# Staging of the split q/k parts through a DRAM buffer, and replication into q_rows/k_rows by halves of eight heads

A Trainium2 kernel in raw Bass, reviewed for correctness before it was run.

## The reference

~~~python
import numpy as np
import jax
import jax.numpy as jnp
def _softmax(x, axis=-1):
    return jax.nn.softmax(x, axis=axis)
def _gelu(x):
    return jax.nn.gelu(x, approximate=True)
def _silu(x):
    return jax.nn.silu(x)
def _sigmoid(x):
    return jax.nn.sigmoid(x)
def _layernorm(x, axis=-1, eps=1e-05):
    m = jnp.mean(x, axis=axis, keepdims=True)
    v = jnp.var(x, axis=axis, keepdims=True)
    return (x - m) / jnp.sqrt(v + eps)
def _scatter_add(tgt, idx, src, axis=0):
    return tgt.at[idx].add(src)
def _segment_sum(src, seg, n):
    return jax.ops.segment_sum(src, seg, n)
kernel_name = 'mk_adaln_d1_jaxref_r4_b8a0bd'
def setup_inputs(seed: int=0):
    np.random.seed(seed)
    _w = jnp.asarray
    def _L0_attn_setup():
        import jax, jax.numpy as jnp
        import numpy as np
        N_EMBD = 256
        N_HEADS = 16
        HEAD_DIM = N_EMBD // N_HEADS
        NUM_BUCKETS = 32
        MAX_DISTANCE = 64
        def _relative_position_bucket(relative_position):
            rp = jnp.maximum(-relative_position, 0)
            max_exact = NUM_BUCKETS // 2
            is_small = rp < max_exact
            rp_f = jnp.maximum(rp, 1).astype(jnp.float32)
            large = max_exact + (jnp.log(rp_f / max_exact) / np.log(MAX_DISTANCE / max_exact) * (NUM_BUCKETS - max_exact)).astype(jnp.int32)
            large = jnp.minimum(large, NUM_BUCKETS - 1)
            return jnp.where(is_small, rp, large)
        key = jax.random.key(seed)
        ks = jax.random.split(key, 10)
        B, S = (2, 512)
        std = 1.0 / np.sqrt(N_EMBD)
        inp = {'hidden_states': jax.random.normal(ks[0], (B, S, N_EMBD), dtype=jnp.float32), 'Wq': jax.random.normal(ks[1], (N_EMBD, N_EMBD), dtype=jnp.float32) * std, 'bq': jnp.zeros((N_EMBD,), jnp.float32), 'Wk': jax.random.normal(ks[2], (N_EMBD, N_EMBD), dtype=jnp.float32) * std, 'bk': jnp.zeros((N_EMBD,), jnp.float32), 'Wv': jax.random.normal(ks[3], (N_EMBD, N_EMBD), dtype=jnp.float32) * std, 'bv': jnp.zeros((N_EMBD,), jnp.float32), 'Wo': jax.random.normal(ks[4], (N_EMBD, N_EMBD), dtype=jnp.float32) * std, 'bo': jnp.zeros((N_EMBD,), jnp.float32), 'rel_bias': jax.random.normal(ks[5], (NUM_BUCKETS, N_HEADS), dtype=jnp.float32) * 0.1}
        return inp
    _L0_attn_in = _L0_attn_setup()
    def _L0_ffn_setup():
        import jax, jax.numpy as jnp
        import numpy as np
        BLOCK = 16
        _GRID = jnp.array([0.0, 0.5, 1.0, 1.5, 2.0, 3.0, 4.0, 6.0], dtype=jnp.float32)
        _MID = jnp.array([0.25, 0.75, 1.25, 1.75, 2.5, 3.5, 5.0], dtype=jnp.float32)
        def fp4_quant_dequant(x):
            shape = x.shape
            xb = x.reshape(shape[:-1] + (shape[-1] // BLOCK, BLOCK))
            scale = jnp.max(jnp.abs(xb), axis=-1, keepdims=True) / 6.0
            scale = jnp.maximum(scale, jnp.float32(1e-12))
            xn = xb / scale
            idx = jnp.searchsorted(_MID, jnp.abs(xn))
            q = _GRID[idx] * jnp.sign(xn) * scale
            return q.reshape(shape)
        def fp4_linear(x, w):
            xq = fp4_quant_dequant(x)
            wq = fp4_quant_dequant(w)
            return jnp.einsum('bsk,nk->bsn', xq, wq)
        key = jax.random.key(seed)
        k1, k2, k3, k4 = jax.random.split(key, 4)
        H, I = (256, 704)
        x = jax.random.normal(k1, (4, 1024, H), dtype=jnp.float32)
        w_gate = jax.random.normal(k2, (I, H), dtype=jnp.float32) * 0.02
        w_up = jax.random.normal(k3, (I, H), dtype=jnp.float32) * 0.02
        w_down = jax.random.normal(k4, (H, I), dtype=jnp.float32) * 0.02
        return {'x': x, 'w_gate': w_gate, 'w_up': w_up, 'w_down': w_down}
    _L0_ffn_in = _L0_ffn_setup()
    _L0_c = _w((lambda *s: np.random.randn(*s).astype(np.float32) * 0.05)(32, 256))
    _L0_wmod = _w((lambda *s: np.random.randn(*s).astype(np.float32) * 0.05)(256, 6 * 256) * 256 ** (-0.5))
    _d = {'L0_attn_hidden_states': _L0_attn_in['hidden_states'], 'L0_attn_Wq': _L0_attn_in['Wq'], 'L0_attn_bq': _L0_attn_in['bq'], 'L0_attn_Wk': _L0_attn_in['Wk'], 'L0_attn_bk': _L0_attn_in['bk'], 'L0_attn_Wv': _L0_attn_in['Wv'], 'L0_attn_bv': _L0_attn_in['bv'], 'L0_attn_Wo': _L0_attn_in['Wo'], 'L0_attn_bo': _L0_attn_in['bo'], 'L0_attn_rel_bias': _L0_attn_in['rel_bias'], 'L0_ffn_w_gate': _L0_ffn_in['w_gate'], 'L0_ffn_w_up': _L0_ffn_in['w_up'], 'L0_ffn_w_down': _L0_ffn_in['w_down'], 'L0_c': _L0_c, 'L0_wmod': _L0_wmod}
    _x0 = _d['L0_attn_hidden_states']
    _d['L0_attn_hidden_states'] = jax.random.normal(jax.random.fold_in(jax.random.key(seed), 1), (32, 512, 256), dtype=_x0.dtype)
    del _x0
    return _d
def reference(L0_attn_hidden_states, L0_attn_Wq, L0_attn_bq, L0_attn_Wk, L0_attn_bk, L0_attn_Wv, L0_attn_bv, L0_attn_Wo, L0_attn_bo, L0_attn_rel_bias, L0_ffn_w_gate, L0_ffn_w_up, L0_ffn_w_down, L0_c, L0_wmod):
    def _L0_attn_ref(hidden_states, Wq, bq, Wk, bk, Wv, bv, Wo, bo, rel_bias):
        import jax, jax.numpy as jnp
        import numpy as np
        N_EMBD = 256
        N_HEADS = 16
        HEAD_DIM = N_EMBD // N_HEADS
        NUM_BUCKETS = 32
        MAX_DISTANCE = 64
        def _relative_position_bucket(relative_position):
            rp = jnp.maximum(-relative_position, 0)
            max_exact = NUM_BUCKETS // 2
            is_small = rp < max_exact
            rp_f = jnp.maximum(rp, 1).astype(jnp.float32)
            large = max_exact + (jnp.log(rp_f / max_exact) / np.log(MAX_DISTANCE / max_exact) * (NUM_BUCKETS - max_exact)).astype(jnp.int32)
            large = jnp.minimum(large, NUM_BUCKETS - 1)
            return jnp.where(is_small, rp, large)
        B, S, _ = hidden_states.shape
        def shape(x):
            return x.reshape(B, S, N_HEADS, HEAD_DIM).transpose(0, 2, 1, 3)
        scale = 1.0 / np.sqrt(HEAD_DIM)
        q = shape(hidden_states @ Wq + bq)
        k = shape(hidden_states @ Wk + bk)
        v = shape(hidden_states @ Wv + bv)
        scores = jnp.einsum('bhqd,bhkd->bhqk', q * scale, k)
        ctx = jnp.arange(S)[:, None]
        mem = jnp.arange(S)[None, :]
        bucket = _relative_position_bucket(mem - ctx)
        position_bias = rel_bias[bucket].transpose(2, 0, 1)[None]
        scores = scores + position_bias * 8.0
        attn = jax.nn.softmax(scores.astype(jnp.float32), axis=-1).astype(scores.dtype)
        ctx_out = jnp.einsum('bhqk,bhkd->bhqd', attn, v)
        ctx_out = ctx_out.transpose(0, 2, 1, 3).reshape(B, S, N_EMBD)
        return ctx_out @ Wo + bo
    def _L0_ffn_ref(x, w_gate, w_up, w_down):
        import jax, jax.numpy as jnp
        import numpy as np
        BLOCK = 16
        _GRID = jnp.array([0.0, 0.5, 1.0, 1.5, 2.0, 3.0, 4.0, 6.0], dtype=jnp.float32)
        _MID = jnp.array([0.25, 0.75, 1.25, 1.75, 2.5, 3.5, 5.0], dtype=jnp.float32)
        def fp4_quant_dequant(x):
            shape = x.shape
            xb = x.reshape(shape[:-1] + (shape[-1] // BLOCK, BLOCK))
            scale = jnp.max(jnp.abs(xb), axis=-1, keepdims=True) / 6.0
            scale = jnp.maximum(scale, jnp.float32(1e-12))
            xn = xb / scale
            idx = jnp.searchsorted(_MID, jnp.abs(xn))
            q = _GRID[idx] * jnp.sign(xn) * scale
            return q.reshape(shape)
        def fp4_linear(x, w):
            xq = fp4_quant_dequant(x)
            wq = fp4_quant_dequant(w)
            return jnp.einsum('bsk,nk->bsn', xq, wq)
        gate = fp4_linear(x, w_gate)
        y = fp4_linear(x, w_up)
        h = jax.nn.silu(gate) * y
        return fp4_linear(h, w_down)
    x = L0_attn_hidden_states
    mod = (_silu(L0_c) @ L0_wmod).reshape(L0_c.shape[0], 6, 1, -1)
    sa, ca, ga, sb, cb, gb = (mod[:, 0], mod[:, 1], mod[:, 2], mod[:, 3], mod[:, 4], mod[:, 5])
    ga = (2 * (ga >= 0) - 1) * jnp.maximum(jnp.abs(ga), 0.25)
    gb = (2 * (gb >= 0) - 1) * jnp.maximum(jnp.abs(gb), 0.25)
    h = _layernorm(x, axis=-1) * (1 + ca) + sa
    x = x + ga * _L0_attn_ref(h, L0_attn_Wq, L0_attn_bq, L0_attn_Wk, L0_attn_bk, L0_attn_Wv, L0_attn_bv, L0_attn_Wo, L0_attn_bo, L0_attn_rel_bias)
    h = _layernorm(x, axis=-1) * (1 + cb) + sb
    x = x + gb * _L0_ffn_ref(h, L0_ffn_w_gate, L0_ffn_w_up, L0_ffn_w_down)
    return x
_drawn_inputs = setup_inputs
def setup_inputs(seed=0):
    import zlib
    import numpy as np
    out = dict(_drawn_inputs(seed))
    spreads = {'L0_attn_bq': (0.0, 0.8),
     'L0_attn_bk': (0.0, 0.8),
     'L0_attn_bv': (0.0, 0.315),
     'L0_attn_bo': (0.0, 0.331)}
    factors = {'L0_attn_rel_bias': 4.441,
     'L0_ffn_w_gate': 8.0,
     'L0_ffn_w_up': 7.898,
     'L0_ffn_w_down': 7.878}
    for name, (base, spread) in spreads.items():
        noise = np.random.default_rng([zlib.crc32(name.encode()), seed]).standard_normal(out[name].shape)
        drawn = base * np.exp(spread * noise) if base else spread * noise
        out[name] = jnp.asarray(drawn.astype(out[name].dtype))
    for name, factor in factors.items():
        out[name] = (out[name] * factor).astype(out[name].dtype)
    return out
~~~

## The kernel before

This version passed the check below.

Parts that the change does not touch are left out, as marked.

~~~python
from contextlib import ExitStack
from functools import lru_cache
import numpy as np
import concourse.bass as bass
from concourse import mybir
F32 = mybir.dt.float32
BF16 = mybir.dt.bfloat16
F16 = mybir.dt.float16
I32 = mybir.dt.int32
ALU = mybir.AluOpType
ACT = mybir.ActivationFunctionType
AX = mybir.AxisListType
P = 128
B, S, D = 32, 512, 256
H, HD = 16, 16
FF = 704
NT = S // P
DT = D // P
FT = -(-FF // P)
FR = FF - (FT - 1) * P
BLK = 16
BUCKETS, MAX_DIST = 32, 64
HALF = 64
NU = S // HALF
TERMS_Q = (0, 1, 2, 0, 1, 0)
TERMS_K = (0, 0, 0, 1, 1, 2)
ROWS_QK = 16 * len(TERMS_Q)
ROW_MAX = ROWS_QK + 3 * NU
MAGIC = 1.5 * 2.0 ** 22
EXPONENT = 0x7F800000
EPS = 1e-5
VW = HD + 1
CHUNK = 256
CHUNKS = [(c, min(CHUNK, FF - c)) for c in range(0, FF, CHUNK)]
G4 = 4
C_ID, C_JLO, C_JHI, C_J2, C_IND, C_E, C_S0, C_S31, C_M = 0, 128, 256, 384, 512, 1024, 1536, 1664, 1792
C_W = C_M + 2 * NU + 4
def bucket_of(d):
# ... lines 39 to 69 left out
class Steps:
    def __init__(self, sem, names):
        self.sem, self.names = sem, names.split()
    def value(self, unit, name):
        return unit * len(self.names) + (self.names.index(name) + 1)
def wait(eng, sem, value):
    if not (isinstance(value, int) and value <= 0):
        eng.wait_ge(sem, value)
def after(eng, steps, unit, name):
    wait(eng, steps.sem, steps.value(unit, name))
def job_table():
    jobs = []
# ... lines 82 to 107 left out
JOBS = job_table()
FIRST, LAST = -2, B + 1
LOOP = (2, B - 2)
# ... lines 111 to 121 left out
TILEWISE = ("ctxT", "wo", "xqT", "g0", "g1", "g2", "hT0", "hT1", "down")
# ... lines 123 to 129 left out
class Iteration:
    def __init__(self, pair, par, steady):
        self.pair, self.par, self.steady, self.n = pair, par, steady, pair * 2 + par
    def fresh(self, eng, s):
# ... lines 134 to 137 left out
        return Iteration(eng.snap(copy, min_val=LOOP[0] // 2, max_val=LOOP[1] // 2 - 1), self.par, True)
    def has(self, shift):
        return self.steady or 0 <= self.n + shift < B
    def has_tile(self, s, lag):
        return self.steady or 0 <= NT * (self.n - 1) + s // 4 - 1 - lag < B * NT
    def tile(self, s, lag):
        return self.n * NT + (s // 4 - 1 - lag - NT)
    def half(self, shift):
        return self.pair + (self.par + shift) // 2
    def has_job(self, s, kind):
# ... lines 148 to 155 left out
    def two_before(self, s, kind):
        at = [(t, k) for t, _, k in JOBS].index((s, kind))
        if self.steady:
            t, _, k = JOBS[at - 2]
            return (self.n - 1 if at < 2 else self.n), t, k
        past = [(m, t, k) for m in range(self.n - 2, self.n + 1) for i, (t, _, k) in enumerate(JOBS)
                if (m < self.n or i < at) and m >= FIRST and has_job(k, m, t)]
        return past[-2] if len(past) > 1 else None
def iterations(eng, emit):
    for n in range(FIRST, LOOP[0]):
        emit(Iteration(n // 2, n % 2, False))
    with eng.Fori(LOOP[0] // 2, LOOP[1] // 2) as pair:
        emit(Iteration(pair, 0, True))
        emit(Iteration(pair, 1, True))
    for n in range(LOOP[1], LAST + 1):
        emit(Iteration(n // 2, n % 2, False))
def build(nc, x, wq, wk, wv, wo, bq, bk, bv, bo, rel, wg, wu, wd, c_t, wmod, cst, rows_dram, band_dram, out):
    with ExitStack() as ctx:
        def sb(name, shape, dt=F32):
            return ctx.enter_context(nc.sbuf_tensor(name, shape, dt))
        def sem(name):
            return ctx.enter_context(nc.semaphore(name))
        q_rows = [sb(f"q_rows{i}", [P, H, S], BF16) for i in range(2)]
        k_rows = [sb(f"k_rows{i}", [P, H, S], BF16) for i in range(2)]
        probs = sb("probs", [P, 2, G4, S])
        parts = sb("parts", [P, 2, 3, DT, S], BF16)
        proj = sb("proj", [P, 2, S])
        h_t = sb("h_t", [P, DT, S])
        values = sb("values", [P, 2, NT, H * VW + 32 - VW])
        x_in = sb("x_in", [P, NT, D])
# ... lines 186 to 222 left out
        ps_s = ctx.enter_context(nc.psum_tensor("ps_s", [P, 3, S], F32))
        ps_m = ctx.enter_context(nc.psum_tensor("ps_m", [P, 2, S], F32))
        ps_o = ctx.enter_context(nc.psum_tensor("ps_o", [P, S], F32))
        ps_x = ctx.enter_context(nc.psum_tensor("ps_x", [P, 2, S], F32))
        loaded, loaded2 = sem("weights_loaded"), sem("rows_loaded")
        setup_stored = sem("setup_stored")
        su_pe, su_act, su_dve, su_pool = sem("setup_pe"), sem("setup_act"), sem("setup_dve"), sem("setup_pool")
        x_loaded = sem("x_loaded")
        xres_loaded = [sem(f"xres_loaded_{t}") for t in range(NT)]
        rows_loaded = [sem("mod_rows_even"), sem("mod_rows_odd")]
        replicated = [sem("q_replicated"), sem("k_replicated")]
        max_placed = [sem("max_placed_0"), sem("max_placed_1")]
        stored = [sem(f"stored_{t}") for t in range(NT)]
        scores_ready, exp_done, pv_done = sem("scores_ready"), sem("exp_done"), sem("pv_done")
        sum_copied = sem("sum_copied")
        mscores_ready, max_done = sem("mscores_ready"), sem("max_done")
        job_ready = sem("job_ready")
        a_dve = Steps(sem("a_dve"), "st0 st1 st2 st3 ag0 ag1 ag2 ag3 xh0 xh1 xh2 xh3")
        a_pool = Steps(sem("a_pool"), "eps rstd col")
        a_act = Steps(sem("a_act"), "h0a h0b h1a h1b p0 p1 p2 p3")
        split_dve = Steps(sem("split_dve"), "hi mid")
        split_pool = Steps(sem("split_pool"), "rest low")
        v_dve = Steps(sem("v_dve"), "v0 v1")
        m_act = Steps(sem("m_act"), "rows")
        o_dve = Steps(sem("o_dve"), "recip ctx")
        f1_act = Steps(sem("f1_act"), "ctxT")
        f1_dve = Steps(sem("f1_dve"), "ga res st ag xh amax scale inv exp magic add sub")
        f1_pool = Steps(sem("f1_pool"), "xplus eps rstd mul add xn q")
        f2_act = Steps(sem("f2_act"), "xqT tanh0 tanh1 tanh2")
# ... lines 252 to 297 left out
        CR = slice(ROWS_QK, P)
        NG = 2 * FT * D
        x_v = x.rearrange("b (t p) d -> p b t d", p=P)
        out_v = out.rearrange("b (t p) d -> p (b t) d", p=P)
        N_LOAD = 16 * 17
        block = ctx.enter_context(nc.Block())
        @block.sync
        def _(sp):
            def load(dst, src):
                sp.dma_start(dst, src).then_inc(loaded, 16)
            load(csb[:, 0:C_W], cst)
            load(c_sb, c_t.rearrange("(t p) b -> p t b", p=P))
# ... lines 310 to 315 left out
            for dst, src in ((w_q, wq), (w_k, wk), (w_v, wv), (w_o, wo)):
                load(dst[:], src.rearrange("(t p) n -> p t n", p=P))
            sp.wait_ge(su_pool, 1)
            for i, w in enumerate((wg, wu)):
                at = i * FT * D
# ... lines 321 to 323 left out
            load(ex[:, 2560:2560 + 2 * FF].rearrange("p (t k) -> p t k", t=2), wd.rearrange("(t p) k -> p t k", p=P))
            sp.wait_ge(su_dve, SD["mrow"])
            sp.dma_start(rows_dram, mrow).then_inc(setup_stored, 16)
            sp.wait_ge(su_act, SA["band"])
            sp.dma_start(band_dram, band_sb).then_inc(setup_stored, 16)
            sp.wait_ge(setup_stored, 32)
            sp.wait_ge(su_pe, SP_["wT"])
            vec = band_dram
            for half in range(2):
                sp.dma_start(hank1[HALF * half:HALF * (half + 1)],
                             bass.AP(vec.tensor, vec.offset, [[1, HALF], [S, H], [1, P]])).then_inc(loaded2, 16)
            sp.dma_start(hank2, bass.AP(vec.tensor, vec.offset + 3 * HALF,
                                        [[1, P], [S, H], [1, 3 * HALF]])).then_inc(loaded2, 16)
            sp.wait_ge(su_dve, SD["end"])
            sp.wait_ge(su_act, SA["end"])
            def load_x(b):
                after(sp, a_dve, b - 1, "xh3")
                sp.dma_start(x_in[:], x_v[:, bass.ds(b, 1), :, :].rearrange("p b t d -> p (b t) d")).then_inc(x_loaded, 16)
            def load_rows(b, par):
                after(sp, f3_dve, NT * (b - 2) + NT - 1, "gb")
                sp.dma_start(mod_rows[:, par].rearrange("p a d -> p (a d)"),
                             rows_dram[bass.ds(b, 1)].rearrange("b a d -> b (a d)").partition_broadcast(P)
                             .rearrange("p b n -> p (b n)")).then_inc(rows_loaded[par], 16)
            def emit(whole):
                it = whole
                n, par = it.n, it.par
                for s in range(16):
                    it = whole.fresh(sp, s)
                    n = it.n
                    if s == 0 and it.has(2):
                        load_x(n + 2)
                    if s == 12 and it.has(0):
                        load_rows(n, par)
                    if s % 4 == 0 and it.has_tile(s, -1):
                        t = s // 4
                        after(sp, f1_pool, it.tile(s, -1) - NT, "xplus")
                        sp.dma_start(x_res[:, t, :], x_v[:, bass.ds(n - 1, 1), t, :].rearrange("p b d -> p (b d)")
                                     ).then_inc(xres_loaded[t], 16)
                    if s in (3, 11):
                        half = 0 if s == 11 else 1
                        shift = 1 if s == 11 else 0
                        if it.has(shift):
                            qr = q_rows[(par + shift) % 2]
                            after(sp, m_act, 2 * (n + shift) + half, "rows")
                            sp.dma_start(qr[ROW_MAX:ROW_MAX + 1, 8 * half:8 * half + 8, :].rearrange(
                                "p h (b q) -> p (h b) q", q=P), max_rows[:, half, :]).then_inc(max_placed[half], 16)
                    if s % 4 == 3 and it.has_tile(s, 2):
                        after(sp, f3_dve, it.tile(s, 2), "out")
                        tt = (s // 4 + NT - 3) % NT
                        sp.dma_start(out_v[:, bass.ds(it.tile(s, 2), 1), :].rearrange("p b d -> p (b d)"),
                                     x_mid[:, tt, :]).then_inc(stored[tt], 16)
                if it.has(2):
                    wait(sp, scores_ready, 64 * (n + 1))
                    for op, dst in ((0, q_rows[par]), (1, k_rows[par])):
                        after(sp, split_pool, 4 * (n + 2) + 2 * op + 1, "low")
                        for term, part in enumerate((TERMS_Q, TERMS_K)[op]):
                            for hh in range(8):
                                sp.dma_start(dst[16 * term:16 * term + 16, hh:H:8, :],
                                             parts[16 * hh:16 * hh + 16, op, part]).then_inc(replicated[op], 16)
            iterations(sp, emit)
            for done in stored:
                sp.wait_ge(done, 16 * B)
        @block.tensor
        def _(pe):
            mm, tr = nc.tensor.matmul, nc.tensor.transpose
            pe.wait_ge(loaded, N_LOAD)
            pe.wait_ge(su_dve, SD["silu"])
            for n in range(3):
                for t in range(DT):
                    m = mm(ps_s[0:B, n, :], c_th[:, t, :], wmod_sb[:, t, S * n:S * (n + 1)],
                           start=t == 0, stop=t == DT - 1)
            m.then_inc(su_pe, 1)
            mm(ps_m[0:H, 0, :], rel_sb, csb[0:BUCKETS, C_E:C_E + S], start=True, stop=True)
            mm(ps_m[:, 1, 0:H], csb[0:BUCKETS, C_S0:C_S0 + P], rel_sb, start=True, stop=True)
            mm(ps_m[:, 1, H:2 * H], csb[0:BUCKETS, C_S31:C_S31 + P], rel_sb, start=True, stop=True).then_inc(su_pe, 1)
            pe.wait_ge(su_act, SA["ident"])
            pe.wait_ge(su_dve, SD["mrow"])
# ... lines 401 to 403 left out
            m.then_inc(su_pe, 1)
            pe.wait_ge(su_pool, SO["wq"])
            job = 0
            for op in range(2):
# ... lines 408 to 427 left out
            def scores(it, s, j):
# ... lines 429 to 431 left out
                if s % 8 == 0 and j == 0:
                    wait(pe, max_placed[s // 8], 16 * (it.n + 1))
                wait(pe, exp_done, it.n * 64 + (at - 2 if at >= 3 else (0, -2, -1)[at]))
                qr, kr = q_rows[it.par], k_rows[it.par]
                k0 = kb * P
                mm(ps_s[:, bank, :], kr[0:ROW_MAX + 1, h, k0:k0 + P], qr[0:ROW_MAX + 1, h, :], start=True, stop=False)
                mm(ps_s[:, bank, k0:k0 + P], rev[:, 0, :], band_t[:, h, :], start=False, stop=False)
                w = min(P, S - k0 - HALF)
                mm(ps_s[:, bank, k0 + HALF:k0 + HALF + w], rev[:, 1, :], band_t[:, h, 0:w],
                   start=False, stop=True).then_inc(scores_ready, 1)
            def maxima(it, s, j):
                shift, h = (1, s - 2) if s >= 2 else (0, s + 14)
                if not it.has(shift):
                    return
                b, par = it.n + shift, (it.par + shift) % 2
                m = b * 64 + (4 * h + j)
                if h == 0 and j == 0:
                    for r in replicated:
                        wait(pe, r, 16 * 48 * (b + 1))
                wait(pe, max_done, m - 1)
                mm(ps_m[:, j % 2, :], q_rows[par][0:ROW_MAX, h, j * P:(j + 1) * P], k_rows[par][0:ROW_MAX, h, :],
                   start=True, stop=False)
                k0, c0 = (0, HALF) if j == 0 else (j * P - HALF, 0)
                mm(ps_m[:, j % 2, k0:j * P + P], rev[:, 2, :], band_m[:, h, c0:], start=False,
                   stop=True).then_inc(mscores_ready, 1)
            def weigh(it, s):
                prev = it.n if s else it.n - 1
                par = it.par if s else 1 - it.par
                if not (it.steady or 0 <= prev < B):
                    return
                u = (s - 1) % 16
                g, kb = u // 4, u % 4
                wait(pe, exp_done, prev * 64 + 4 * (u + 1))
                if u == 0:
                    after(pe, v_dve, prev, "v1")
                if kb == 0:
                    wait(pe, sum_copied, prev * 4 + g)
                for j in range(G4):
                    h = G4 * g + j
# ... lines 471 to 473 left out
            def job(it, s, kind):
# ... lines 475 to 482 left out
                tile = it.tile(s, {"ctxT": 0, "wo": 0, "hT0": 2, "hT1": 2, "down": 2}.get(kind, 1))
                t = (s // 4 + 7 - {"ctxT": 0, "wo": 0, "hT0": 2, "hT1": 2, "down": 2}.get(kind, 1)) % NT
                if kind in ("xT0", "xT1"):
                    half = int(kind[2])
                    after(pe, a_dve, n + 2, f"xh{2 * half + 1}")
                    for k in range(2):
                        for dt in range(DT):
                            m = tr(ps[:, (k * DT + dt) * P:(k * DT + dt + 1) * P],
                                   x_hat[:, 2 * half + k, dt * P:(dt + 1) * P], ident[:])
                elif kind[0] == "p":
                    p = int(kind[1])
                    w = (w_q, w_k)[p // 2]
                    after(pe, a_act, n + 2, "h1b")
                    for dt in range(DT):
                        m = mm(ps[:, :], w[:, dt, (p % 2) * P:(p % 2 + 1) * P], h_t[:, dt, :],
                               start=dt == 0, stop=dt == DT - 1)
                elif kind[0] == "v":
                    after(pe, a_act, n + 1, "h1b")
                    for k in range(2):
                        tt = 2 * int(kind[1]) + k
                        for dt in range(DT):
                            m = mm(ps[:, k * D:(k + 1) * D], h_t[:, dt, tt * P:(tt + 1) * P], w_v[:, dt, :],
                                   start=dt == 0, stop=dt == DT - 1)
                elif kind in ("m0", "m1"):
                    half = int(kind[1])
                    shift = 1 - half
                    wait(pe, max_done, (n + shift) * 64 + 32 * (half + 1))
                    m = tr(ps[0:32, 0:P], neg_max[:, (par + shift) % 2, 32 * half:32 * half + 32], ident[:])
                elif kind == "oT":
                    g = (s // 4 + 3) % 4
                    wait(pe, sum_copied, (n if s >= 4 else n - 1) * 4 + g + 1)
                    for k in range(NT):
                        m = tr(ps[:, k * P:(k + 1) * P], o_t[:, g % 2, k * P:(k + 1) * P], ident[:])
# ... lines 516 to 565 left out
        def _(act):
            A = nc.scalar.activation
            act.wait_ge(loaded, N_LOAD)
            A(c_th, c_sb, ACT.Tanh, scale=0.5).then_inc(su_act, 1)
            A(ident[:], csb[:, C_ID:C_ID + P], ACT.Copy).then_inc(su_act, 1)
            act.wait_ge(su_pe, SP_["mod"])
            A(mod[:, 0:2 * S], ps_s[0:B, 0:2, :].rearrange("p a s -> p (a s)"), ACT.Copy).then_inc(su_act, 1)
            A(mod2[:, 0:S], ps_s[0:B, 2, :], ACT.Copy).then_inc(su_act, 1)
            act.wait_ge(su_pe, SP_["rel"])
            A(band_sb, ps_m[0:H, 0, :], ACT.Copy).then_inc(su_act, 1)
            A(c031, ps_m[:, 1, 0:2 * H], ACT.Copy).then_inc(su_act, 1)
# ... lines 577 to 597 left out
            def emit(whole):
                it = whole
                n, par = it.n, it.par
                for s in range(16):
# ... lines 602 to 604 left out
                    if r == 0:
                        ob = n if s >= 4 else n - 1
                        og = (g + 3) % 4
                        if it.steady or 0 <= ob < B:
                            wait(act, pv_done, ob * 16 + 4 * (og + 1))
                            after(act, o_dve, ob * 4 + og - 2, "ctx")
                            A(o_t[:, og % 2, :], ps_o[:], ACT.Copy).then_inc(sum_copied, 1)
                    for j in range(4):
                        if it.has(0):
                            e = n * 64 + (4 * s + j)
                            wait(act, scores_ready, e + 1)
                            if j == 0:
                                wait(act, pv_done, n * 16 + (s - 1))
                            A(probs[:, s % 2, j, :], ps_s[:, (4 * s + j) % 3, :], ACT.Exp).then_inc(exp_done, 1)
                        for slot, pos, kind in JOBS:
                            if (slot, pos) != (s, j) or not it.has_job(s, kind):
                                continue
                            if kind in ("xT0", "xT1"):
                                half = int(kind[2])
                                ps = read_job(it, s, kind)
                                after(act, a_pool, n + 2, "col")
                                if half == 0:
                                    after(act, v_dve, n + 1, "v1")
                                src = ps.rearrange("p (k t q) -> p k t q", k=2, t=DT)
                                for dt in range(DT):
                                    i = A(h_t[:, dt, 2 * half * P:(2 * half + 2) * P].rearrange("p (k q) -> p k q", k=2),
                                          src[:, :, dt, :], ACT.Identity, scale=mod_col[:, dt:dt + 1],
                                          bias=mod_col[:, 2 + dt:3 + dt]).then_inc(a_act.sem, 1)
                            elif kind[0] == "p":
                                p = int(kind[1])
                                ps = read_job(it, s, kind)
                                after(act, split_pool, 4 * (n + 2) + p - 2, "low")
                                i = A(proj[:, p % 2, :], ps, ACT.Identity, scale=0.25 if p < 2 else 1.0,
                                      bias=(b_q, b_k)[p // 2][:, p % 2:p % 2 + 1]).then_inc(a_act.sem, 1)
                            elif kind in ("m0", "m1"):
                                half = int(kind[1])
                                b = n + 1 - half
                                ps = read_job(it, s, kind)
                                wait(act, max_placed[half], 16 * b)
                                i = A(max_rows[:, half, :], ps[0:32, 0:P], ACT.Copy).then_inc(m_act.sem, 1)
                            elif kind == "ctxT":
                                ps = read_job(it, s, kind)
                                after(act, f1_dve, it.tile(s, 1), "ga")
                                i = A(ctx_t[:].rearrange("p a q -> p (a q)"), ps[:, 0:D], ACT.Copy).then_inc(f1_act.sem, 1)
                            elif kind == "xqT":
                                ps = read_job(it, s, kind)
                                after(act, f2_dve, it.tile(s, 2), "h2")
                                i = A(xq_t[:].rearrange("p a q -> p (a q)"), ps[:, 0:D], ACT.Copy).then_inc(f2_act.sem, 1)
                            elif kind[0] == "g":
                                c = int(kind[1])
                                ps = read_job(it, s, kind)
                                if c == 0:
                                    after(act, f2_dve, it.tile(s, 2), "u2")
                                if c == 2:
                                    after(act, f2_dve, it.tile(s, 1), "u0")
                                w = CHUNKS[c][1]
                                A(tanh[:, c % 2, 0:w], ps[:, 0:w], ACT.Tanh, scale=0.5).then_inc(f2_act.sem, 1)
                            elif kind == "hT0":
                                ps = read_job(it, s, kind)
                                after(act, f3_dve, it.tile(s, 3), "gb")
# ... lines 665 to 671 left out
        def _(dve):
# ... lines 673 to 699 left out
            for k, (w, n) in enumerate(((raw[:, 0:NG], NG), (ex[:, 2560:2560 + 2 * FF], 2 * FF))):
# ... lines 701 to 708 left out
                mark(f"inv{k}")
                dve.wait_ge(su_pool, SO["wq"] - 3 + 2 * k)
                step(v.tensor_scalar(e.bitcast(I32), xn.bitcast(I32), EXPONENT, None, ALU.bitwise_and))
                step(v.tensor_scalar(e, e, 1.0, MAGIC, ALU.max, ALU.mult))
                step(v.tensor_tensor(xn, xn, e, ALU.add))
                step(v.tensor_tensor(xn, xn, e, ALU.subtract))
                mark(f"round{k}")
                dve.wait_ge(su_pool, SO["wq"] - 2 + 2 * k)
            for i in range(3):
                step(v.tensor_copy(rev[:, i, :], csb[:, C_JLO + P * i:C_JLO + P * (i + 1)]))
            dve.wait_ge(su_act, SA["rel"])
            def over_u(ap):
                return ap.unsqueeze(2).broadcast_to([P - ROWS_QK, H, NU])
            def over_h(ap):
                return ap.unsqueeze(1).broadcast_to([P - ROWS_QK, H, NU])
            step(v.tensor_tensor(kc[0][CR], over_u(c031[CR, 0:H]), over_h(csb[CR, C_M:C_M + NU]), ALU.mult))
# ... lines 725 to 751 left out
            def read_job(it, s, kind):
                number, bank = it.job(s, kind)
                dve.wait_ge(job_ready, number + 1)
                return ps_x[:, bank, :]
            def blocks(ap):
                return ap.rearrange("p (a b) -> p a b", b=BLK)
            def reduce_max(it, s, j):
# ... lines 759 to 761 left out
                b, par = it.n + shift, (it.par + shift) % 2
                wait(dve, mscores_ready, b * 64 + (4 * h + j + 1))
                if h % 8 == 0 and j == 0:
                    after(dve, m_act, 2 * (b - 2) + h // 8, "rows")
                v.tensor_reduce(neg_max[:, par, 4 * h + j:4 * h + j + 1], ps_m[:, j % 2, :], AX.X, ALU.max,
                                negate=True).then_inc(max_done, 1)
            def emit(whole):
                it = whole
                n, par = it.n, it.par
                for s in range(16):
# ... lines 772 to 774 left out
                    for j in range(4):
                        reduce_max(it, s, j)
                        if (s, j) == (3, 1) and it.has(2):
                            wait(dve, x_loaded, 16 * (n + 3))
                            for t in range(NT):
                                v.bn_stats(stats[:, t, :], x_in[:, t, :]).then_inc(a_dve.sem, 1)
                            after(dve, a_dve, n + 2, "st3")
                            v.memset(wait_pad[:], 0.0)
                            for t in range(NT):
                                v.bn_aggr(mean_var[:, t, :], stats[:, t, :]).then_inc(a_dve.sem, 1)
                        if (s, j) == (4, 1) and it.has(2):
                            after(dve, a_pool, n + 2, "rstd")
                            after(dve, a_act, n + 1, "h1b")
                            for t in range(NT):
                                v.tensor_scalar(x_hat[:, t, :], x_in[:, t, :], mean_var[:, t, 0:1], rstd[:, t:t + 1],
                                                ALU.subtract, ALU.mult).then_inc(a_dve.sem, 1)
                        if s in (7, 8, 11, 12) and it.has(2):
                            p = {7: 0, 8: 1, 11: 2, 12: 3}[s]
                            unit = 4 * (n + 2) + p
                            if j == 0:
                                after(dve, a_act, n + 2, f"p{p}")
                                if p == 0:
                                    for k in range(2):
                                        wait(dve, replicated[k], 16 * 48 * (n + 2))
                                v.tensor_copy(parts[:, p // 2, 0, p % 2, :], proj[:, p % 2, :]).then_inc(split_dve.sem, 1)
                            if j == 2:
                                after(dve, split_pool, unit, "rest")
                                v.tensor_copy(parts[:, p // 2, 1, p % 2, :], proj[:, p % 2, :]).then_inc(split_dve.sem, 1)
                        if s in (1, 2) and j == 3 and it.has(1):
                            k = s - 1
                            ps = read_job(it, s, f"v{k}")
                            o = values[:, 1 - par, 2 * k:2 * k + 2, 0:H * VW].rearrange("p t (h c) -> p t h c", c=VW)
                            for tt in range(2):
                                i = v.tensor_tensor(o[:, tt, :, 1:VW],
                                                    ps[:, tt * D:(tt + 1) * D].rearrange("p (h c) -> p h c", c=HD),
                                                    v_bias[:].rearrange("p (h c) -> p h c", c=HD), ALU.add)
                            i.then_inc(v_dve.sem, 1)
                        if (r, j) == (1, 2) and it.has_job(s, "oT"):
                            og = (g + 3) % 4
                            ob = n if s >= 4 else n - 1
                            opar = par if s >= 4 else 1 - par
                            unit = ob * 4 + og
                            ps = read_job(it, s, "oT")
# ... lines 818 to 827 left out
                        if r in (1, 2) and it.has_tile(s, 0):
                            u = it.tile(s, 0)
                            t = (g + 7) % NT
                            rp = 1 - par if s >= 4 else par
                            if (r, j) == (1, 0):
                                number, bank = it.job(s - 1, "wo")
                                dve.wait_ge(job_ready, number + 1)
                                wait(dve, rows_loaded[rp], 16 * (it.half(-1 if s >= 4 else -2) + 1))
                                wait(dve, stored[t], 16 * (n - 1 if s >= 4 else n - 2))
                                v.tensor_tensor(x_mid[:, t, :], ps_x[:, bank, 0:D], mod_rows[:, rp, 0, :],
                                                ALU.mult).then_inc(f1_dve.sem, 1)
# ... lines 839 to 846 left out
                            if (r, j) == (1, 1):
                                after(dve, f1_pool, u, "rstd")
                                if it.has_job(s - 1, "xqT"):
                                    wait(dve, job_ready, it.job(s - 1, "xqT")[0] + 1)
                                v.tensor_scalar(ffn_in[:], x_mid[:, t, :], mean_var2[:, 0:1], rstd2[:],
                                                ALU.subtract, ALU.mult).then_inc(f1_dve.sem, 1)
                            if (r, j) == (1, 3):
                                after(dve, f1_pool, u, "add")
# ... lines 855 to 861 left out
                            if (r, j) == (2, 1):
# ... lines 863 to 869 left out
                                after(dve, f1_dve, u, "add")
                                v.tensor_tensor(ffn_in[:], ffn_in[:], exp2[:], ALU.subtract).then_inc(f1_dve.sem, 1)
                        if r in (1, 2, 3) and it.has_tile(s, 1):
                            u = it.tile(s, 1)
# ... lines 874 to 899 left out
                        if (r, j) == (0, 1) and it.has_tile(s, 2):
                            u = it.tile(s, 2)
# ... lines 902 to 910 left out
                            after(dve, f3_dve, u, "add")
                            v.tensor_tensor(hid, hid, exp3[:], ALU.subtract).then_inc(f3_dve.sem, 1)
                        if (r, j) == (3, 3) and it.has_tile(s, 2):
                            u = it.tile(s, 2)
# ... lines 915 to 924 left out
        def _(pool):
# ... lines 926 to 932 left out
            for k, (w, n) in enumerate(((raw[:, 0:NG], NG), (ex[:, 2560:2560 + 2 * FF], 2 * FF))):
                nb = n // BLK
                def b16(ap):
                    return ap[:, 0:nb].unsqueeze(2).broadcast_to([P, nb, BLK])
                wb = w.rearrange("p (a b) -> p a b", b=BLK)
# ... lines 938 to 943 left out
            pool.wait_ge(su_act, SA["end"])
            def spread(ap, nb):
                return ap.unsqueeze(2).broadcast_to([P, nb, BLK])
            def blocks(ap):
                return ap.rearrange("p (a b) -> p a b", b=BLK)
            def emit(whole):
                it = whole
                n, par = it.n, it.par
                for s in range(16):
# ... lines 953 to 955 left out
                    if r == 0 and it.has_tile(s, 2):
                        u, t = it.tile(s, 2), (g + 5) % NT
# ... lines 958 to 960 left out
                    if r == 0 and it.has_tile(s, 0):
                        u, t = it.tile(s, 0), (g + 7) % NT
                        rp = 1 - par if s >= 4 else par
                        wait(pool, xres_loaded[t], 16 * ((n if s >= 4 else n - 1)))
                        wait(pool, rows_loaded[rp], 16 * (it.half(-1 if s >= 4 else -2) + 1))
                        after(pool, f1_dve, u - 1, "res")
                        q.tensor_tensor(x_plus[:], x_res[:, t, :], mod_rows[:, rp, 1, :],
                                        ALU.add).then_inc(f1_pool.sem, 1)
                    if r == 1 and it.has_tile(s, 0):
                        u, t = it.tile(s, 0), (g + 7) % NT
# ... lines 971 to 982 left out
                    if r == 2 and it.has_tile(s, 0):
                        u = it.tile(s, 0)
                        after(pool, f1_dve, u, "sub")
                        q.tensor_tensor(blocks(ffn_in[:]), blocks(ffn_in[:]), spread(scale2[:], D // BLK),
                                        ALU.mult).then_inc(f1_pool.sem, 1)
                    if s in (7, 8, 11, 12) and it.has(2):
                        p = {7: 0, 8: 1, 11: 2, 12: 3}[s]
                        unit = 4 * (n + 2) + p
                        pr = proj[:, p % 2, :]
                        after(pool, split_dve, unit, "hi")
                        q.tensor_tensor(pr, pr, parts[:, p // 2, 0, p % 2, :], ALU.subtract).then_inc(split_pool.sem, 1)
                        after(pool, split_dve, unit, "mid")
                        q.tensor_tensor(parts[:, p // 2, 2, p % 2, :], pr, parts[:, p // 2, 1, p % 2, :],
                                        ALU.subtract).then_inc(split_pool.sem, 1)
                    if r == 3 and it.has_tile(s, 1):
                        u, t = it.tile(s, 1), (g + 6) % NT
                        after(pool, f2_dve, u, "inv")
                        q.tensor_tensor(blocks(hidden[:, t % 2, :]), blocks(hidden[:, t % 2, :]),
                                        spread(inv3[:], FF // BLK), ALU.mult).then_inc(f2_pool.sem, 1)
                    if s == 3 and it.has(2):
                        after(pool, a_dve, n + 2, "ag3")
                        q.tensor_tensor(mean_var[:, :, 1], mean_var[:, :, 1], eps[:], ALU.add).then_inc(a_pool.sem, 1)
                        after(pool, a_pool, n + 2, "eps")
                        q.tensor_tensor(rstd[:], mean_var[:, :, 1], neg_half[:], ALU.pow).then_inc(a_pool.sem, 1)
                        after(pool, a_act, n + 1, "h1b")
                        q.tensor_copy(mod_col[:], mod_cols[:, bass.ds(n + 2, 1), :].rearrange("p b c -> p (b c)")
                                      ).then_inc(a_pool.sem, 1)
            iterations(pool, emit)
SP_ = {"mod": 1, "rel": 2, "modT": 3, "wT": 3 + 4 * DT + FT}
SA = {"ident": 2, "mod": 4, "band": 5, "rel": 6, "w": 7, "end": 7 + 4 * DT + FT}
SD = {"silu": 2, "mrow": 19, "inv0": 22, "round0": 26, "inv1": 29, "round1": 33, "end": 33 + 3 + 11 + 5 + 4}
SO = {"wq": 7, "end": 7}
_INS = ["x", "wq", "wk", "wv", "wo", "bq", "bk", "bv", "bo", "rel", "wg", "wu", "wd", "c_t", "wmod", "cst"]
def kernel(**inputs):
# ... lines 1017 to 1020 left out
    arrays = {
        "x": get("attn_hidden_states"), "wq": get("attn_Wq"), "wk": get("attn_Wk"), "wv": get("attn_Wv"),
        "wo": get("attn_Wo"), "bq": np.ascontiguousarray(get("attn_bq").reshape(DT, P).T),
        "bk": np.ascontiguousarray(get("attn_bk").reshape(DT, P).T), "bv": get("attn_bv"), "bo": get("attn_bo"),
        "rel": get("attn_rel_bias"), "wg": get("ffn_w_gate"), "wu": get("ffn_w_up"), "wd": get("ffn_w_down"),
        "c_t": np.ascontiguousarray(get("c").T), "wmod": get("wmod"), "cst": constants(),
    }
    nc = bacc.Bacc("TRN2", target_bir_lowering=False, num_devices=1)
    aps = [nc.dram_tensor(f"in_{n}", arrays[n].shape, F32, kind="ExternalInput").ap() for n in _INS]
    rows = nc.dram_tensor("mod_rows_dram", (B, 5, D), F32, kind="Internal").ap()
    band = nc.dram_tensor("band_dram", (H, S), F32, kind="Internal").ap()
    out = nc.dram_tensor("out", (B, S, D), F32, kind="ExternalOutput").ap()
    build(nc, *aps, rows, band, out)
    r = run_bass_kernel_spmd(nc, [{f"in_{n}": arrays[n] for n in _INS}], core_ids=[0])
    return r.results[0]["out"]
~~~

## The change

The old version copied the three bf16 parts of q and k from SBUF into the row tiles with 96 small DMAs at the end of each iteration. The new one stores each projection's parts once into `parts_dram` and reads them back with a head-splitting rearrange, so that 24 larger DMAs do the same work. The projection order becomes q-half 0, k-half 0, q-half 1, k-half 1. Heads 0–7 can then be replicated in mid-iteration while heads 8–15 follow at the end.

~~~diff
--- before.py
+++ after.py
@@ -25,8 +25,9 @@
 TERMS_Q = (0, 1, 2, 0, 1, 0)
 TERMS_K = (0, 0, 0, 1, 1, 2)
 ROWS_QK = 16 * len(TERMS_Q)
 ROW_MAX = ROWS_QK + 3 * NU
+N_REP = 2 * len(TERMS_Q)
 MAGIC = 1.5 * 2.0 ** 22
 EXPONENT = 0x7F800000
 EPS = 1e-5
 VW = HD + 1
@@ -168,9 +169,9 @@
         emit(Iteration(pair, 0, True))
         emit(Iteration(pair, 1, True))
     for n in range(LOOP[1], LAST + 1):
         emit(Iteration(n // 2, n % 2, False))
-def build(nc, x, wq, wk, wv, wo, bq, bk, bv, bo, rel, wg, wu, wd, c_t, wmod, cst, rows_dram, band_dram, out):
+def build(nc, x, wq, wk, wv, wo, bq, bk, bv, bo, rel, wg, wu, wd, c_t, wmod, cst, rows_dram, band_dram, parts_dram, out):
     with ExitStack() as ctx:
         def sb(name, shape, dt=F32):
             return ctx.enter_context(nc.sbuf_tensor(name, shape, dt))
         def sem(name):
@@ -229,9 +230,10 @@
         su_pe, su_act, su_dve, su_pool = sem("setup_pe"), sem("setup_act"), sem("setup_dve"), sem("setup_pool")
         x_loaded = sem("x_loaded")
         xres_loaded = [sem(f"xres_loaded_{t}") for t in range(NT)]
         rows_loaded = [sem("mod_rows_even"), sem("mod_rows_odd")]
-        replicated = [sem("q_replicated"), sem("k_replicated")]
+        parts_stored = [sem(f"parts_stored_{p}") for p in range(4)]
+        replicated = [sem("heads_0_7_replicated"), sem("heads_8_15_replicated")]
         max_placed = [sem("max_placed_0"), sem("max_placed_1")]
         stored = [sem(f"stored_{t}") for t in range(NT)]
         scores_ready, exp_done, pv_done = sem("scores_ready"), sem("exp_done"), sem("pv_done")
         sum_copied = sem("sum_copied")
@@ -343,14 +345,30 @@
                 after(sp, f3_dve, NT * (b - 2) + NT - 1, "gb")
                 sp.dma_start(mod_rows[:, par].rearrange("p a d -> p (a d)"),
                              rows_dram[bass.ds(b, 1)].rearrange("b a d -> b (a d)").partition_broadcast(P)
                              .rearrange("p b n -> p (b n)")).then_inc(rows_loaded[par], 16)
+            def replicate(it, half):
+                wait(sp, scores_ready, 64 * it.n + 32 * (half + 1))
+                for op, dst in ((0, q_rows[it.par]), (1, k_rows[it.par])):
+                    wait(sp, parts_stored[2 * half + op], 16 * (it.n + 3))
+                    src = parts_dram[it.par, half, op].rearrange("(h d) c n -> c d h n", d=HD)
+                    for term, part in enumerate((TERMS_Q, TERMS_K)[op]):
+                        sp.dma_start(dst[16 * term:16 * term + 16, 8 * half:8 * half + 8, :],
+                                     src[part]).then_inc(replicated[half], 16)
             def emit(whole):
                 it = whole
                 n, par = it.n, it.par
                 for s in range(16):
                     it = whole.fresh(sp, s)
                     n = it.n
+                    if s in (8, 9, 12, 13) and it.has(2):
+                        p = {8: 0, 9: 1, 12: 2, 13: 3}[s]
+                        after(sp, split_pool, 4 * (n + 2) + p, "low")
+                        wait(sp, replicated[p // 2], 16 * N_REP * (n + 1))
+                        sp.dma_start(parts_dram[par, p // 2, p % 2], parts[:, p % 2, :, p // 2, :]
+                                     ).then_inc(parts_stored[p], 16)
+                    if s == 10 and it.has(2):
+                        replicate(it, 0)
                     if s == 0 and it.has(2):
                         load_x(n + 2)
                     if s == 12 and it.has(0):
                         load_rows(n, par)
@@ -372,15 +390,9 @@
                         tt = (s // 4 + NT - 3) % NT
                         sp.dma_start(out_v[:, bass.ds(it.tile(s, 2), 1), :].rearrange("p b d -> p (b d)"),
                                      x_mid[:, tt, :]).then_inc(stored[tt], 16)
                 if it.has(2):
-                    wait(sp, scores_ready, 64 * (n + 1))
-                    for op, dst in ((0, q_rows[par]), (1, k_rows[par])):
-                        after(sp, split_pool, 4 * (n + 2) + 2 * op + 1, "low")
-                        for term, part in enumerate((TERMS_Q, TERMS_K)[op]):
-                            for hh in range(8):
-                                sp.dma_start(dst[16 * term:16 * term + 16, hh:H:8, :],
-                                             parts[16 * hh:16 * hh + 16, op, part]).then_inc(replicated[op], 16)
+                    replicate(it, 1)
             iterations(sp, emit)
             for done in stored:
                 sp.wait_ge(done, 16 * B)
         @block.tensor
@@ -444,11 +456,10 @@
                 if not it.has(shift):
                     return
                 b, par = it.n + shift, (it.par + shift) % 2
                 m = b * 64 + (4 * h + j)
-                if h == 0 and j == 0:
-                    for r in replicated:
-                        wait(pe, r, 16 * 48 * (b + 1))
+                if h % 8 == 0 and j == 0:
+                    wait(pe, replicated[h // 8], 16 * N_REP * (b + 1))
                 wait(pe, max_done, m - 1)
                 mm(ps_m[:, j % 2, :], q_rows[par][0:ROW_MAX, h, j * P:(j + 1) * P], k_rows[par][0:ROW_MAX, h, :],
                    start=True, stop=False)
                 k0, c0 = (0, HALF) if j == 0 else (j * P - HALF, 0)
@@ -490,12 +501,12 @@
                             m = tr(ps[:, (k * DT + dt) * P:(k * DT + dt + 1) * P],
                                    x_hat[:, 2 * half + k, dt * P:(dt + 1) * P], ident[:])
                 elif kind[0] == "p":
                     p = int(kind[1])
-                    w = (w_q, w_k)[p // 2]
+                    w, half = (w_q, w_k)[p % 2], p // 2
                     after(pe, a_act, n + 2, "h1b")
                     for dt in range(DT):
-                        m = mm(ps[:, :], w[:, dt, (p % 2) * P:(p % 2 + 1) * P], h_t[:, dt, :],
+                        m = mm(ps[:, :], w[:, dt, half * P:(half + 1) * P], h_t[:, dt, :],
                                start=dt == 0, stop=dt == DT - 1)
                 elif kind[0] == "v":
                     after(pe, a_act, n + 1, "h1b")
                     for k in range(2):
@@ -633,10 +644,10 @@
                             elif kind[0] == "p":
                                 p = int(kind[1])
                                 ps = read_job(it, s, kind)
                                 after(act, split_pool, 4 * (n + 2) + p - 2, "low")
-                                i = A(proj[:, p % 2, :], ps, ACT.Identity, scale=0.25 if p < 2 else 1.0,
-                                      bias=(b_q, b_k)[p // 2][:, p % 2:p % 2 + 1]).then_inc(a_act.sem, 1)
+                                i = A(proj[:, p % 2, :], ps, ACT.Identity, scale=1.0 if p % 2 else 0.25,
+                                      bias=(b_q, b_k)[p % 2][:, p // 2:p // 2 + 1]).then_inc(a_act.sem, 1)
                             elif kind in ("m0", "m1"):
                                 half = int(kind[1])
                                 b = n + 1 - half
                                 ps = read_job(it, s, kind)
@@ -792,15 +803,13 @@
                             p = {7: 0, 8: 1, 11: 2, 12: 3}[s]
                             unit = 4 * (n + 2) + p
                             if j == 0:
                                 after(dve, a_act, n + 2, f"p{p}")
-                                if p == 0:
-                                    for k in range(2):
-                                        wait(dve, replicated[k], 16 * 48 * (n + 2))
-                                v.tensor_copy(parts[:, p // 2, 0, p % 2, :], proj[:, p % 2, :]).then_inc(split_dve.sem, 1)
+                                wait(dve, parts_stored[p], 16 * (n + 2))
+                                v.tensor_copy(parts[:, p % 2, 0, p // 2, :], proj[:, p % 2, :]).then_inc(split_dve.sem, 1)
                             if j == 2:
                                 after(dve, split_pool, unit, "rest")
-                                v.tensor_copy(parts[:, p // 2, 1, p % 2, :], proj[:, p % 2, :]).then_inc(split_dve.sem, 1)
+                                v.tensor_copy(parts[:, p % 2, 1, p // 2, :], proj[:, p % 2, :]).then_inc(split_dve.sem, 1)
                         if s in (1, 2) and j == 3 and it.has(1):
                             k = s - 1
                             ps = read_job(it, s, f"v{k}")
                             o = values[:, 1 - par, 2 * k:2 * k + 2, 0:H * VW].rearrange("p t (h c) -> p t h c", c=VW)
@@ -989,11 +998,11 @@
                         p = {7: 0, 8: 1, 11: 2, 12: 3}[s]
                         unit = 4 * (n + 2) + p
                         pr = proj[:, p % 2, :]
                         after(pool, split_dve, unit, "hi")
-                        q.tensor_tensor(pr, pr, parts[:, p // 2, 0, p % 2, :], ALU.subtract).then_inc(split_pool.sem, 1)
+                        q.tensor_tensor(pr, pr, parts[:, p % 2, 0, p // 2, :], ALU.subtract).then_inc(split_pool.sem, 1)
                         after(pool, split_dve, unit, "mid")
-                        q.tensor_tensor(parts[:, p // 2, 2, p % 2, :], pr, parts[:, p // 2, 1, p % 2, :],
+                        q.tensor_tensor(parts[:, p % 2, 2, p // 2, :], pr, parts[:, p % 2, 1, p // 2, :],
                                         ALU.subtract).then_inc(split_pool.sem, 1)
                     if r == 3 and it.has_tile(s, 1):
                         u, t = it.tile(s, 1), (g + 6) % NT
                         after(pool, f2_dve, u, "inv")
@@ -1029,7 +1038,8 @@
     aps = [nc.dram_tensor(f"in_{n}", arrays[n].shape, F32, kind="ExternalInput").ap() for n in _INS]
     rows = nc.dram_tensor("mod_rows_dram", (B, 5, D), F32, kind="Internal").ap()
     band = nc.dram_tensor("band_dram", (H, S), F32, kind="Internal").ap()
     out = nc.dram_tensor("out", (B, S, D), F32, kind="ExternalOutput").ap()
-    build(nc, *aps, rows, band, out)
+    parts = nc.dram_tensor("parts_dram", (2, DT, 2, P, 3, S), BF16, kind="Internal").ap()
+    build(nc, *aps, rows, band, parts, out)
     r = run_bass_kernel_spmd(nc, [{f"in_{n}": arrays[n] for n in _INS}], core_ids=[0])
     return r.results[0]["out"]
~~~

## The check

The check is the build for the chip, then a run in the instruction-level simulator with its race detector on. The run must end, and the outputs must be finite and agree with the reference within bounds. The ways it can end:

A. it passes
B. a data race: two accesses to the same memory (SBUF, PSUM or DRAM) that nothing orders, a PSUM bank conflict among them
C. a semaphore race: a wait that different increments can meet, or an increment or clear that is not ordered with a wait and can change what the wait sees
D. deadlock or hang: instructions wait on each other for ever, whether the build finds the cycle, the simulator stops, or the run times out
E. NaN or inf turns up in an output or on the way
F. wrong values: finite, but they differ from the reference by more than the check allows
G. a read of memory that was never written or still holds another tile's data, or an access out of bounds
H. the build refuses the kernel: no space, an operand or instruction that the hardware rules do not allow, or a check of the builder such as low-precision accumulation
I. the chip stops the program with an error

## The review, before the run

**Layout.** `parts` is [P, op, part, half, S]. The store takes `parts[:, p % 2, :, p // 2, :]` ([128, 3, 512]) into `parts_dram[par, p // 2, p % 2]`, which has the same shape.

The read-back `"(h d) c n -> c d h n"` gives [16, 8, 512] per part. It lands at heads `8 * half:8 * half + 8`, and the old `hh:H:8` mapping also put row 16·hh of half dt at head hh + 8·dt.

Weights, scale and bias all switch to op = p % 2 and half = p // 2: `w[:, dt, half * P:...]`, `1.0 if p % 2 else 0.25`, `(b_q, b_k)[p % 2][:, p // 2:...]`. DVE and Pool use the same indices. Closed.

**Counts.** `replicated[half]` gains 2 ops × 6 terms × 16 = 192 per batch, and `16 * N_REP` is 192. PE waits 192(b+1) at h = 0 and h = 8. `parts_stored[p]` gains 16 per batch, and SP waits 16(n+3) for batch n+2. DVE waits 16(n+2), which is batch n+1's store, before overwriting `parts`. All agree, also at n = -2, where values ≤ 0 are skipped.

**parts in SBUF.** SP's store waits for `"low"`. Pool reaches it only after `"mid"`, so hi, mid and low are all written. DVE's hi waits for the previous store. Pool's low and DVE's mid follow that hi through the split chain. A store of half 0 still in flight while DVE writes half 1 touches different bytes.

**parts_dram.** The read follows `parts_stored`. The overwrite by batch n+2 waits `replicated[p // 2], 16 * N_REP * (n + 1)`, so batch n's reads of that parity are finished.

**q_rows/k_rows reuse.** Half 0 for batch n+2 waits for `scores_ready` 64n+32, which is slots 0–7, heads 0–7 of batch n. Half 1 waits for 64n+64. The maxima of batch n on those heads precede these scores on PE. In iteration n the remaining maxima use the other parity, except heads 14 and 15 at s = 0 and 1.

**Mixed increments on `replicated`.** This place deserves the least trust. The old DVE wait on `replicated` kept consecutive batches apart, and it is gone. If batches b and b+1 were in flight together, 192(b+1) could be met by a mixture.

- From n = 0 on: half 0 of batch n+2 is issued after the scores of PE slot 7. PE waited for `replicated[0]` of batch n+1 at slot 2. Half 1 follows the slot 15 scores, and the matching wait is at slot 10.
- At n = -1 the `scores_ready` values are -32 and 0, so both waits vanish. Half 0 of batch 1 still needs p0's store, hence PE's p0 job, which needs the x_hat that DVE makes at slot 4. That follows PE's slot 2 wait on batch 0.
- Half 1 at n = -1 comes after the p3 store in SP order. DVE takes p2 and p3 at slots 11 and 12, so those jobs should sit after the slot 10 wait. SP at slot 11 also waits for the m0 result, which needs the slot 9 maxima. The exact job slots are not shown; this is the residual risk.

**Deadlock.** SP now blocks at slots 8, 9, 10, 12 and 13.

- The store at slot 8 needs Pool slot 7. Pool's `x_res` tiles were issued four slots earlier, and mod rows in the previous iteration.
- PE slot 8 needs `max_placed[1]`, issued at SP slot 3.
- DVE's `stored[t]` waits at slots 5, 9 and 13 refer to SP slot 15 of the previous iteration and slots 3 and 7 of this one.
- Pool slot 12 needs the load that SP issues at slot 8, which needs Pool slot 7.
- The slot 13 store needs Pool slot 12.

No cycle appears.

**Build.** Four more semaphores. The source rows are contiguous 1 KiB runs, and the `Internal` tensor's argument order matches `build`. The SBUF operand steps partitions only in dim 0, as the Trainium skill's SBUF page requires. Extra register expressions on SP are few.

**Numerics.** The same bf16 values go through DRAM uncast.

Chances: A 87%, B 3%, C 4%, D 2%, E 0.5%, F 1%, G 0.5%, H 1.5%, I 0.5%.

Forecast: A

## The result

The version passed the check.

## Which parts matter

Each of these was run through the same check:

- the change without its part at lines 353 to 382 (from `if s == 0 and it.has(2):`) of the kernel before: failed with a data race ("RaceCondition: Single-core race (core 0) / READ(parts) without proper synchronization with prior op WRITE(parts) which is DVE instruction #74, but this READ is only synchronized with DVE instructions through #73. The current op is SDMA packets on HWDGE queue of SP (qSPDynamicHW) engines 0,1,2,3,4,5,6,7,8,9,10,11,12,13,14,15 (#23 on engine 0). / Prior Instruction I-11030 : DVE TensorCopy wait:S[a_act]>=7 out=[dt.bfloat16@parts_set+512:[[6144, 128], [1, 512]]] in=[dt.float32@proj_set:[[1024, 128], [1, 512]]]  update:S[split_dve]++1")
- the change without its part at lines 637 to 802 (from `i = A(proj[:, p % 2, :], ps, ACT.Identity, scale=0.25 if p < 2 else 1.`) of the kernel before: read memory that it had not written, or went out of bounds ("RuntimeError: Attempt to read data for sbuf tensor parts (id: 11) accessed memory that's uninitialized")

## Why

**Index order across engines.** The new job order is p = 0, 1, 2, 3 for q half 0, k half 0, q half 1, k half 1, and every user must agree on it. DVE writes `parts[:, p % 2, 0, p // 2, :]`, Pool reads and writes with the same two indices, and SP stores `parts[:, p % 2, :, p // 2, :]`. One run decides this.

With the ACT and DVE parts put back to the old order, DVE at p = 1 writes `[0, 0, 1]`. Pool, already on the new order, reads `[1, 0, 0]`. Nothing has written that block, and the run stopped on "accessed memory that's uninitialized". The message does not name the reader; that Pool's first subtract is the reader follows from the code. The scale and bias belong to the same restored part, so their separate effect was not run.

**A store or copy may start only when its projection is complete.** The new store waits for its own unit: `after(sp, split_pool, 4 * (n + 2) + p, "low")`. The run with the old copy loop restored shows what this guards. For op 0 the old loop waits for unit 1's `"low"`, then reads both halves of q, but q half 1 is now unit 2.

The message fits exactly. One row of `parts` is 2·3·2·512 = 6144 elements, and offset 512 is op 0, part 0, half 1. The writer's `a_act>=7` is `p2` of batch 0, since `p2` is the seventh of eight names. So the read was not ordered after DVE's hi copy for p = 2.

**`parts` reused.** DVE waits `parts_stored[p], 16 * (n + 2)` before it writes batch n+2, so the store of batch n+1 has landed. Pool's low and DVE's mid come after that hi through `split_dve` and `split_pool`. The same order also follows from another path: SP issues the x load of batch n+2 after its waits on all four `parts_stored` counts of batch n+1, and DVE waits for that load at slot 3.

**`parts_dram`.** SP waits `parts_stored[2 * half + op], 16 * (it.n + 3)` before reading back. Before overwriting the same parity it waits `replicated[p // 2], 16 * N_REP * (n + 1)`, which counts batch n's copies. Being on the same queue would not give this order; the semaphores do.

**`q_rows` and `k_rows`.** Half 0 of batch n+2 is written while heads 8–15 of batch n are still in use. The ranges differ, and `64 * it.n + 32 * (half + 1)` means the 32 scores of slots 0–7, groups 0 and 1, are done. Dropping the `+ 1` would take that guarantee out of this wait; whether other waits would still hold the copy back was not run.

**Counts on `replicated`.** One half takes 2 ops × 6 terms × 16 = 192, which is `16 * N_REP`. Twelve DMAs share one semaphore, so only the whole sum is a safe wait, and two batches must not overlap on it.

- From n = 0 on, `scores_ready` at 64n + 32 comes after PE's slot 2 wait for batch n+1. At 64n + 64 it comes after the slot 10 wait.
- At n = −1 those waits are skipped, and DVE order closes the gap. Half 0 needs x_hat, which DVE makes at slot 4 after its slot 2 maxima. The p2 hi copy at slot 11 follows `reduce_max` of slot 10. Each of those maxima needs PE's wait on batch 0 first.

**What is not settled.** The job table and parts of the PE and DVE bodies are left out, so the freedom from deadlock rests on the passing run. No run removed a single wait, so no run shows which waits are needed and which are implied by others.

## On a chip

The pass does not show how the DRAM store and read-back behave under real DMA timing, where being on one queue does not order the read-back after the store. The Trainium skill's page "DMA: Bandwidth & Descriptors" says that the full completion count means the data has landed, and the code waits for full counts on `parts_stored` and `replicated`. Whether the chip run gains speed rests on nothing shown.

## The review in hindsight

The forecast was right. The steps that decided it were the index check across PE, ACT, DVE, Pool and SP, and the 192-per-half count with the argument that two batches never overlap on `replicated`. The runs with parts restored agree with the first: mixing the old and the new order gave an uninitialized read in one case and a race in the other.

One real flaw: for half 1 at n = −1 the review wrote "The exact job slots are not shown; this is the residual risk." The slots were not needed. DVE's hi copy for p2 stands at slot 11 after `reduce_max(it, s, j)`. DVE has by then passed the maxima of slot 10, which need PE's wait on `replicated[1]`. SP's store of p2 waits for the `"low"` that follows this copy. The printed DVE loop closes the case, given that `reduce_max` maps slots to heads as `maxima` does. The 4% for C was therefore more caution than the code called for.

## What to carry to other kernels

When a change reorders the units of a pipeline, recompute every index and every unit number in every engine that uses them: with two engines left on the old order, another engine read unwritten memory here, and a wait naming the old unit became a race. When a buffer is staged through DRAM, look for six waits: on the full write, before the read-back, before the source is overwritten, before the DRAM slot is reused, before the read-back overwrites its destination, and before that destination is read. Where many DMAs share one semaphore, wait only for the total of a batch and show that the next batch cannot start early; the Trainium skill's page "DMA: Bandwidth & Descriptors" warns that a later DMA's increments can fill an earlier count.
